# A change to a kernel

A Trainium2 kernel in raw Bass. Each change is traced through the code before it is run; then its result is given, and at the end why.

## The inputs

From the reference program:

~~~python
kernel_name = 'mk_cond_resid_d4_seqx_r4_aca9e0'
~~~

The reference program's inputs, by name, type and shape:

~~~text
x: float32 [64, 64, 512]
itok_B_1_198: int32 [64]
itok_B_0_7: int32 [64]
fside_8xS_0: float32 [8, 64]
L0_cond_weights: float32 [200, 64, 64]
L1_cond_weights: float32 [8, 64, 64]
L2_cond_weights: float32 [8, 64, 64]
L3_cond_Wg: float32 [512, 2048]
L3_cond_Wu: float32 [512, 2048]
L3_cond_Wd: float32 [2048, 512]
L3_cond_Ag: float32 [8, 512, 16]
L3_cond_Bg: float32 [8, 16, 2048]
L3_cond_Au: float32 [8, 512, 16]
L3_cond_Bu: float32 [8, 16, 2048]
L3_cond_Ad: float32 [8, 2048, 16]
L3_cond_Bd: float32 [8, 16, 512]
~~~

## The kernel

This version passes the check below. Parts that the changes do not touch are left out, as marked.

~~~python
from contextlib import ExitStack
import concourse.bass as bass
from concourse import mybir
F32 = mybir.dt.float32
F32R = mybir.dt.float32r
I32 = mybir.dt.int32
U32 = mybir.dt.uint32
ALU = mybir.AluOpType
ACT = mybir.ActivationFunctionType
P = 128
SAMPLES, C, T = 64, 64, 512
ADAPTERS, RANK = 8, 16
HIDDEN = 2048
KC = T // P
BLOCKS = HIDDEN // P
PAIRS = SAMPLES // 2
QUARTERS = 4
QP = PAIRS // QUARTERS
TP = QP // 2
TOK = TP * P
SUPER = BLOCKS // 2
UNITS = BLOCKS + 1
A11, S1, A12, S2, A22_T3, S3, A22 = range(7)
S4 = A22_T3
KH = 2 * TOK
# ... lines 26 to 35 stand in the diff
BDN_AT = 14
# ... lines 37 to 42 stand in the diff
            return ctx.enter_context(nc.sbuf_tensor(name, shape, dt))
        def bank(name):
            return ctx.enter_context(nc.psum_tensor(name, [P, 512], F32))
        def sem(name):
            return ctx.enter_context(nc.semaphore(name))
        xo_hi = sb("xo_hi", [P, 7, KH], F32R)
        xo_lo = sb("xo_lo", [P, 7, KH], F32R)
        acc = sb("acc", [P, 2, QP, T])
# ... lines 51 to 61 stand in the diff
        up0 = sb("up0", [P, TOK])
        up1 = sb("up1", [P, TOK])
        h_hi = sb("h_hi", [P, 2, 2, TOK], F32R)
        h_lo = sb("h_lo", [P, 2, 2, TOK], F32R)
        st_hi = sb("st_hi", [P, 4, WH])
        st_lo = sb("st_lo", [P, 7, WH])
# ... lines 68 to 91 left out
        px = bank("px")
        py = bank("py")
# ... lines 94 to 99 stand in the diff
            return ap.bitcast(F32)
        def part(ap):
            return ap.bitcast(F32R)
# ... lines 103 to 117 left out
        a2_raw = [acc[:, 1, i:i + 2, :].rearrange("p a n -> p (a n)") for i in (0, 6)]
        s_raw = {S1: acc[:, 1, 2:4, :].rearrange("p a n -> p (a n)"), S2: acc[:, 1, 4:6, :].rearrange("p a n -> p (a n)"),
                 S3: vacc[:, :, :].rearrange("p a n -> p (a n)"),
                 S4: wd_raw[:, :, :].rearrange("p a n -> p (a n)")[:, 0:KH]}
        layer_banks = pd + [px, py, pv, pz]
        turn_banks = [py, pv, py, pv]
# ... lines 124 to 131 stand in the diff
        consts = sem("consts")
        pool_step = sem("pool_step")
# ... lines 134 to 144 left out
        pick_made = sem("pick_made")
# ... lines 146 to 156 left out
        o_a2_kept = sem("o_a2_kept")
        o_s1_sum = sem("o_s1_sum")
# ... lines 159 to 166 stand in the diff
        turn_kept = sem("turn_kept")
        s1_summed = sem("s1_summed")
        s2_summed = sem("s2_summed")
        turn_summed = sem("turn_summed")
        turn_hi = sem("turn_hi")
        turn_lo_v = sem("turn_lo_v")
        turn_lo_p = sem("turn_lo_p")
# ... lines 174 to 179 left out
        layer_add = sem("layer_add")
        raw_in = sem("raw_in")
# ... lines 182 to 187 stand in the diff
        b_got_in = [sem(f"b_got_in{t}") for t in range(2)]
        p1_mm = sem("p1_mm")
        p5_mm = sem("p5_mm")
        p6_mm = sem("p6_mm")
        p2_mm = sem("p2_mm")
        p7_mm = sem("p7_mm")
        p3_mm = sem("p3_mm")
        lora22_mm = sem("lora22_mm")
        p4_mm = sem("p4_mm")
        s1_kept = sem("s1_kept")
        s5_kept = sem("s5_kept")
        s2_kept = sem("s2_kept")
        c11_done = sem("c11_done")
        u3_done = sem("u3_done")
        c12_done = sem("c12_done")
        c22_done = sem("c22_done")
        c21_kept = sem("c21_kept")
        silu0_done = sem("silu0_done")
        h_done = [sem(f"h_done{t}") for t in range(2)]
        h_hi_done = [sem(f"h_hi_done{t}") for t in range(2)]
        h_lo_done = [sem(f"h_lo_done{t}") for t in range(2)]
        down_half = sem("down_half")
        down_mm = sem("down_mm")
        down_add = sem("down_add")
        ua_hi_done = sem("ua_hi_done")
        ua_done = sem("ua_done")
# ... lines 214 to 224 left out
        def phase(q, m, t):
            return q * 2 * SUPER + 2 * m + t
        def blocks_done(q, b):
            return q * BLOCKS + b + 1
# ... lines 229 to 254 left out
        def parts_at(q, b):
            return turn_at(q, b - 1)
        def turns(q, j):
            return TP * q + j + 1
        def piece_at(q, b):
            return b + 2 if q == 0 and b + 2 < PIECES else None
        def piece(k):
            if k == 0:
                return slice(0, 4), slice(0, 2 * BW)
# ... lines 264 to 270 stand in the diff
            return [v[:, 0, :], v[:, 1, :]]
        def st_hi_of(lo):
            if lo == 0:
                return part(st_hi[:, :, :])
            return v[:, :, :].rearrange("p a n -> p (a n)")[:, 0:3 * WH].rearrange("p (k n) -> p k n", k=3)
        @block.sync
        def _(sp):
            def load_x(q, t):
                src = x[16 * q + 8 * t:16 * q + 8 * t + 8].rearrange("(q s) c t -> (s c) q t", s=2)
# ... lines 280 to 284 left out
            def next_weights(n):
                for g in range(4):
                    sp.wait_ge(w_done[g], n + 2)
                load_weights(n + 2)
# ... lines 289 to 302 stand in the diff
                sp.wait_ge(b_lo_done, k + 1)
                for g, st in enumerate((st_hi, st_lo)):
# ... lines 305 to 311 stand in the diff
                    sp.dma_start(xops[g, lo:hi, :, first:first + P].rearrange("k p n -> p k n"),
                                 st[:, :, c * P:(c + 1) * P]).then_inc(xops_out[lo // 4], 16)
            def store_last_pairs():
                q = QUARTERS - 1
                for p in range(TP, QP):
                    first = 2 * (QP * q + p)
# ... lines 318 to 320 left out
            def store_y(q, t):
                first = 16 * q + 8 * t
# ... lines 323 to 325 left out
            sp.dma_start(ints[:, 0, :], subject.partition_broadcast(P)).then_inc(ints_in, 16)
            sp.dma_start(w2_four, w2_rows.rearrange("p (j n) -> p j n", j=TP)).then_inc(e0_in, 16)
            sp.dma_start(w1_four, w1_pairs.rearrange("p (j n) -> p j n", j=TP)).then_inc(e0_in, 16)
# ... lines 329 to 339 stand in the diff
            for g in range(4):
                sp.wait_ge(w_done[g], 1)
# ... lines 342 to 348 stand in the diff
                n = unit(q, b)
                if b == 0 and q:
# ... lines 351 to 356 stand in the diff
                        load_b(k + 1)
                    store_b(k)
                if b == 2 and q + 1 < QUARTERS:
                    sp.wait_ge(p2_mm, n + 1)
# ... lines 361 to 364 left out
                if parts_at(q, b) is not None:
                    j = parts_at(q, b)
                    for done, (lo, hi) in ((turn_lo_v, (0, 4)), (turn_lo_p, (4, 7))):
                        sp.wait_ge(turn_hi, 2 * turns(q, j) - (hi == 4))
                        store_parts(0, j, lo, hi, st_hi_of(lo).bitcast(F32))
                        sp.wait_ge(done, turns(q, j))
                        store_parts(1, j, lo, hi, st_lo[:, lo:hi, :])
                if (q, b) == (0, BDN_AT - 1):
# ... lines 373 to 381 stand in the diff
                    for done, k in ((p1_mm, A11), (p5_mm, S1), (p6_mm, S2), (p2_mm, A12), (p7_mm, S3), (p3_mm, S4),
                                    (p4_mm, A22)):
# ... lines 384 to 401 stand in the diff
            chain = [0]
# ... lines 403 to 441 left out
            def down_low(n):
                gp.wait_ge(dn_hi_done, n + 1)
                low(wd_lo[:, n % 2, :], wd_raw[:, n % 2, :], wd_hi[:, n % 2, :]).then_inc(dn_done, 1)
            def h_low(q, b, t):
                gp.wait_ge(h_hi_done[t], blocks_done(q, b))
                low(h_lo[:, t, b % 2, :], (g1 if t else g0)[:, :], h_hi[:, t, b % 2, :]).then_inc(h_lo_done[t], 1)
            for q, b in units():
# ... lines 449 to 451 left out
                if (q, b) == (0, BDN_AT):
                    gp.wait_ge(bdn_hi_done, 1)
                    low(bdn_lo[:, :], st_lo[:, 0:2, :].rearrange("p k n -> p (k n)"), bdn_hi[:, :]
# ... lines 455 to 485 stand in the diff
            def copy(dst, src):
                return act.activation(dst, src, ACT.Copy)
# ... lines 488 to 501 stand in the diff
            act.dma_start(ints[:, 1, :], adapter.partition_broadcast(P)).then_inc(ints_in, 16)
# ... lines 503 to 523 left out
            def keep_s1(n):
                act.wait_ge(p1_mm, n + 1)
                copy(g0[:, :], px[:, :]).then_inc(s1_kept, 1)
            def keep_s5(n):
                act.wait_ge(p5_mm, n + 1)
                copy(up1[:, :], py[:, :]).then_inc(s5_kept, 1)
# ... lines 530 to 545 stand in the diff
                    act.wait_ge(bdown_mm, q * QP + TP * t)
                copy(v_parts(q, t)[0], vacc[:, t, :]).then_inc(v_hi_done, 1)
            def ua_high(q, t, m):
                src = ((g0, up0), (g1, up1))[t][m]
                if q:
                    act.wait_ge(down_mm, 5 * (phase(q - 1, SUPER - 1, t) + 1))
                if (t, m) == (0, 0):
                    act.wait_ge(c11_done, unit(q, -1) + 1)
                elif (t, m) == (0, 1):
                    act.wait_ge(c12_done, unit(q, -1) + 1)
                elif (t, m) == (1, 0):
                    act.wait_ge(c21_kept, unit(q, -1) + 1)
# ... lines 558 to 600 stand in the diff
                    act.wait_ge(turn_mm, turns(q, j))
                    if turns(q, j) > 1:
# ... lines 603 to 610 stand in the diff
                if piece_at(q, b) is not None:
                    b_high(piece_at(q, b))
                if (q, b) == (0, BDN_AT):
                    act.wait_ge(bdn_in, 16)
                    copy(bdn_hi[:, :], st_lo[:, 0:2, :].rearrange("p k n -> p (k n)")).then_inc(bdn_hi_done, 1)
                j = parts_at(q, b)
                if j is not None:
                    act.wait_ge(turn_summed, turns(q, j))
# ... lines 619 to 625 stand in the diff
                    act.activation(g0[:, :], g0[:, :], ACT.Silu).then_inc(silu0_done, 1)
                else:
                    ua_high(q, 0, 0)
                i = pair_at(q, b)
                if i is not None:
                    pair = PAIR_ORDER[i]
# ... lines 632 to 638 stand in the diff
                    if b < 2:
                        act.wait_ge(sel_mm, q * QP + TP)
                    else:
                        act.wait_ge(down_mm, 5 * (phase(q, b // 2 - 1, 0) + 1))
# ... lines 643 to 647 left out
                if b >= 0:
                    if b == 0:
                        act.wait_ge(ua_done, 4 * q + 4)
                    else:
                        act.wait_ge(h_lo_done[1], blocks_done(q, b - 1))
                    act.activation(g1[:, :], px[:, :], ACT.Silu).then_inc(c21_kept, 1)
                else:
# ... lines 655 to 661 stand in the diff
                    if b < 2:
                        act.wait_ge(sel_mm, (q + 1) * QP)
                    elif b % 2 == 0:
                        act.wait_ge(down_half, phase(q, b // 2 - 1, 1) + 1)
# ... lines 666 to 675 left out
        def _(dve):
# ... lines 677 to 717 left out
            def tables():
                link(dve.memset(pattern[:, :, :], 0.0))
                for part in range(2):
                    for term in (part, part + 2):
                        dve.tensor_scalar(pattern[:, part, term * RANK:(term + 1) * RANK], r_int2[:, :],
# ... lines 723 to 737 stand in the diff
                dve.tensor_tensor(to(3), raw_w(1), to(1), ALU.subtract).then_inc(t_done, 1)
            def weights_low(n, g):
                lo, hi = GROUPS[g]
                src = w_raw[:, :, g, :] if g < 3 else w_raw[:, 1:2, 3, :]
                dve.wait_ge(w_hi_done[g], n + 1)
                dve.tensor_tensor(wg_lo[:, lo:hi, :], src, wg_hi[:, lo:hi, :], ALU.subtract).then_inc(w_done[g], 1)
# ... lines 744 to 748 left out
            def o_combine(t):
                dve.wait_ge(of_mm, t + 1)
                dve.tensor_tensor(f_four[t], four((pv, py)[t][:, :]), eb_four[t], ALU.add).then_inc(of_add, 1)
# ... lines 752 to 759 stand in the diff
                for j in range(TP):
                    p = q * QP + TP * t + j
                    if p >= TP:
                        dve.wait_ge(sel_mm, p - TP + 1)
                    dve.tensor_tensor(
                        sel[:, j],
                        pattern[:, :, :].unsqueeze(2).to_broadcast([P, 2, 2, 4 * RANK]),
                        onehot[:, 2 * p:2 * p + 2].unsqueeze(1).unsqueeze(3).to_broadcast([P, 2, 2, 4 * RANK]),
                        ALU.mult).then_inc(sel_done, 1)
# ... lines 769 to 807 left out
            for j in range(TP):
                dve.wait_ge(o_a1_hi, j + 1)
                ins = dve.tensor_tensor(
                    xo_lo[:, A11:A12 + 1:2, :].rearrange("p k (c n) -> p k c n", c=2)[:, :, :, j * P:(j + 1) * P],
                    pd[j][:, :].rearrange("p (k c n) -> p k c n", k=2, c=2),
# ... lines 813 to 820 stand in the diff
            dve.wait_ge(o_s1_sum, 2)
            for j in range(TP):
                dve.tensor_tensor(of_pair(s_raw[S2], j), of_pair(s_raw[S1], j), chunks(pd[j][:, 0:WH]), ALU.subtract
                                  ).then_inc(o_s2_sum, 1)
            o_low(S1, s_raw[S1])
            dve.wait_ge(e_out, 2 * 16)
            for j in range(TP):
                dve.tensor_tensor(of_pair(s_raw[S3], j), chunks(pd[j][:, 0:WH]), of_pair(a2_raw[0], j), ALU.subtract
                                  ).then_inc(o_s3_sum, 1)
            o_low(S2, s_raw[S2])
            dve.wait_ge(o_s2_sum, TP)
            for j in range(TP):
# ... lines 833 to 840 stand in the diff
                dve.wait_ge(turn_kept, g)
                dve.tensor_tensor(a(S1), st_a21[:, :], a(A22), ALU.add).then_inc(s1_summed, 1)
                dve.tensor_tensor(a(S3), a(A11), st_a21[:, :], ALU.subtract)
# ... lines 844 to 846 left out
                dve.tensor_tensor(a(S4), a(A12), a(S2), ALU.subtract).then_inc(turn_summed, 1)
            def token_low(q, j):
# ... lines 849 to 854 stand in the diff
                    dve.wait_ge(down_mm, 5 * d + r + 1)
# ... lines 856 to 868 left out
            def v_mask(q, t):
                first = 2 * (q * QP + TP * t)
# ... lines 871 to 875 left out
            def v_low(q, t):
                dve.wait_ge(v_hi_done, 2 * q + t + 1)
                hi, lo = v_parts(q, t)
                dve.tensor_tensor(lo, vacc[:, t, :], hi, ALU.subtract).then_inc(v_done, 1)
            def finish(q, t, pairs=range(TP)):
                for j in pairs:
                    dve.wait_ge(bdown_mm, q * QP + TP * t + j + 1)
                    dst = acc[:, q % 2, TP * t + j, :]
                    dve.tensor_tensor(dst, finish_bank(q, t, j)[:, :], dst, ALU.add).then_inc(y_add, 1)
            def ua_low(q, t, m, nth):
# ... lines 886 to 891 stand in the diff
                    dve.tensor_tensor(
                        u[:, m, t * TOK:(t + 1) * TOK].rearrange("p (j s c) -> p j s c", j=TP, s=2),
# ... lines 894 to 911 stand in the diff
                    e = made(q, i)
                    dve.wait_ge(e_mm, e)
                    if e > 1:
# ... lines 915 to 945 stand in the diff
                    dve.tensor_tensor(g0[:, :], g0[:, :], up0[:, :], ALU.mult).then_inc(h_done[0], 1)
# ... lines 947 to 970 stand in the diff
                    if last:
                        v_low(q, phase_at[2])
                if b == BLOCKS - 1 and q + 1 < QUARTERS:
# ... lines 974 to 979 left out
        def _(pe):
# ... lines 981 to 1002 left out
            def turn(par, t, j, psum):
                for c in range(KC):
# ... lines 1005 to 1022 stand in the diff
                        if half == 0 and j == 0 and layer:
                            pe.wait_ge(layer_add, layer)
                        if half == 0 and j in (1, 3) and turned:
# ... lines 1026 to 1032 left out
                        else:
                            ins = split_product(pd[j][:, :], [s[:, j * P:(j + 1) * P] for s in hs],
                                                [w[:, half, 0:T] for w in (wd_hi, wd_lo)],
                                                start=(half == 0), stop=(half == 1))
                        if half:
                            ins.then_inc(down_mm, 1)
# ... lines 1039 to 1045 stand in the diff
                        for part, ua in enumerate((h_hi, h_lo)):
                            ins = pe.matmul(psum[:, j * P:(j + 1) * P],
                                            sel[:, j, part].rearrange("p s e -> p (s e)"),
                                            ua[:, t, m, j * P:(j + 1) * P], start=(part == 0), stop=(part == 1))
                    ins.then_inc(sel_mm, 1)
            def finish(q, t):
                pe.wait_ge(v_done, 2 * q + t + 1)
                vs = v_parts(q, t)
                for j in range(TP):
                    cols = slice(j * P, (j + 1) * P)
                    if t and q + 1 < QUARTERS:
                        pe.wait_ge(y_add, q * QP + j + 1)
                    elif t:
                        pe.wait_ge(down_add, added(phase(q, SUPER - 1, 1), j))
                    elif q + 1 == QUARTERS and j == TP - 1:
                        pe.wait_ge(y_add, q * QP + 1)
                    for i, (vp, w) in enumerate(((vs[0], bdn_hi), (vs[0], bdn_lo), (vs[1], bdn_hi))):
                        ins = pe.matmul(finish_bank(q, t, j)[:, :], vp[:, cols], w[:, :], start=(i == 0), stop=(i == 2))
                    ins.then_inc(bdown_mm, 1)
# ... lines 1065 to 1113 left out
            for q, b in units():
# ... lines 1115 to 1118 left out
                first = n == 0
# ... lines 1120 to 1126 stand in the diff
                    pe.wait_ge(o_layer_a, TP + 1)
                if adapters:
# ... lines 1129 to 1147 left out
                if j is not None:
                    pe.wait_ge(layer_add, made(q, 2 * j + 1))
                    pe.wait_ge(down_add, 5 * phases_before(q, b))
                    turn((q + 1) % 2, 0, j, pd[1])
# ... lines 1152 to 1158 stand in the diff
                product(px, S2, False, True).then_inc(p6_mm, 1)
                if i is not None:
# ... lines 1161 to 1164 left out
                if not first:
# ... lines 1166 to 1172 left out
                    ins = product(pz, A12, True, True)
                    if not adapters:
                        pe.wait_ge(b_got_in[0], (q * SUPER + b // 2 + 1) * TP * 16)
# ... lines 1176 to 1182 stand in the diff
                product(px, S3, False, True).then_inc(p7_mm, 1)
                if i is not None:
# ... lines 1185 to 1199 left out
                ins.then_inc(p3_mm, 1)
                if not adapters:
                    pe.wait_ge(c11_done, n + 1)
# ... lines 1203 to 1209 stand in the diff
                ins = product(px, A22, False, True)
                if not adapters:
                    ins = lora(px, b, 0, 1)
# ... lines 1213 to 1287 left out
~~~

## The check

Each version is built for the chip and then run in the instruction-level simulator with its race detector on. The run must end, and the outputs must be finite and agree with the reference within bounds. A version can fail by a data race, a semaphore race, a deadlock, NaN or inf, wrong values, a read of memory that it has not written, or a refusal by the build. The simulator fills memory that was never written with NaN and refuses most reads of bytes that still belong to an earlier tile.

## Change 1, to the kernel above

~~~diff
--- before.py
+++ after.py
@@ -26,10 +26,12 @@
 WH = 2 * P
 DOWN_COLS = T + P
 GROUPS = ((0, 2), (2, 4), (4, 6), (6, 7))
+HIGH_ORDER = (S1, A22, S2, S3, S4)
+LOW_ORDER = (S1, S2, S3, S4, A22)
 PAIR_ORDER = (0, 4, 1, 5, 2, 6, 3, 7)
 PAIRS_FROM = 3
 TURNS_FROM = 5
-WARM_UP = (8, 1, 9, 4)
+WARM_UP = (14, 4, 9, 4)
 SUBJECTS = 200
 BW = 4 * P
 PIECES = SUPER - 1
@@ -37,6 +39,8 @@
 def cond_resid_kernel(nc, x, subject, adapter, w0_rows, w1_pairs, w2_rows, bias_pairs, w_gu, w_dn, b_rows, bd_rows, out):
     b_table = [nc.dram_tensor(f"b_table{m}", (2 * P, BW), F32).ap() for m in range(SUPER)]
     e_table = nc.dram_tensor("e_table", (2 * ADAPTERS * C, P), F32).ap()
+    wg_parts = nc.dram_tensor("wg_parts", (UNITS, P, 2, 7, WH), F32).ap()
+    wd_parts = nc.dram_tensor("wd_parts", (BLOCKS, P, 2, DOWN_COLS), F32).ap()
     xops = nc.dram_tensor("xops", (2, 7, P, KH), F32).ap()
     with ExitStack() as ctx:
         def sb(name, shape, dt=F32):
@@ -51,11 +55,9 @@
         u = sb("u", [P, 2, 2 * TOK], F32R)
         vacc = sb("vacc", [P, 2, TOK])
         w_raw = sb("w_raw", [P, 2, 4, WH])
-        wg_hi = sb("wg_hi", [P, 7, WH], F32R)
-        wg_lo = sb("wg_lo", [P, 7, WH], F32R)
+        wg = sb("wg", [P, 2, 7, WH], F32R)
         wd_raw = sb("wd_raw", [P, 2, DOWN_COLS])
-        wd_hi = sb("wd_hi", [P, 2, DOWN_COLS], F32R)
-        wd_lo = sb("wd_lo", [P, 2, DOWN_COLS], F32R)
+        wd = sb("wd", [P, 2, 2, DOWN_COLS], F32R)
         b_got = sb("b_got", [P, QP, BW], F32R)
         g0 = sb("g0", [P, TOK])
         g1 = sb("g1", [P, TOK])
@@ -94,6 +96,8 @@
         pz = bank("pz")
         pd = [bank(f"pd{i}") for i in range(4)]
         pv = bank("pv")
+        wg_hi, wg_lo = wg[:, 0], wg[:, 1]
+        wd_hi, wd_lo = wd[:, :, 0], wd[:, :, 1]
         def four(ap):
             return ap.rearrange("p (j n) -> p j n", j=TP)
         def raw(ap):
@@ -124,8 +128,8 @@
         ints_in = sem("ints_in")
         bias_in = sem("bias_in")
         e0_in = sem("e0_in")
-        b_in = [sem(f"b_in{i}") for i in range(PIECES)]
-        b_out = [sem(f"b_out{i}") for i in range(PIECES)]
+        b_in = [sem(f"b_in{i}") for i in range(2)]
+        b_out = [sem(f"b_out{i}") for i in range(2)]
         bdn_in = sem("bdn_in")
         e_out = sem("e_out")
         oe_in = [sem(f"oe_in{i}") for i in range(2)]
@@ -159,8 +163,8 @@
         o_s2_sum = sem("o_s2_sum")
         o_s3_sum = sem("o_s3_sum")
         o_s4_sum = sem("o_s4_sum")
-        o_hi = [sem(f"o_hi{k}") for k in range(7)]
-        o_done = [sem(f"o_done{k}") for k in range(7)]
+        o_hi = sem("o_hi")
+        o_done = sem("o_done")
         x_in = [[sem(f"x_in{p}{t}") for t in range(2)] for p in range(2)]
         y_out = [[sem(f"y_out{p}{t}") for t in range(2)] for p in range(2)]
         turn_mm = sem("turn_mm")
@@ -182,6 +186,10 @@
         t_done = sem("t_done")
         w_hi_done = [sem(f"w_hi_done{g}") for g in range(4)]
         w_done = [sem(f"w_done{g}") for g in range(4)]
+        w_out = [sem(f"w_out{g}") for g in range(4)]
+        w_in = [sem(f"w_in{g}") for g in range(4)]
+        dn_out = [sem(f"dn_out{i}") for i in range(2)]
+        parts_in = [sem(f"parts_in{i}") for i in range(2)]
         dn_in = [sem(f"dn_in{i}") for i in range(2)]
         dn_hi_done = sem("dn_hi_done")
         dn_done = sem("dn_done")
@@ -264,7 +272,9 @@
             first = 2 * (k % 2)
             return slice(first, first + 2), slice((k + 1) * BW, (k + 2) * BW)
         def piece_out(k):
-            return (4 if k == 0 else 2) * 16
+            return 16 * sum(4 if i == 0 else 2 for i in range(k % 2, k + 1, 2))
+        def splits(n):
+            return n + 1 < UNITS
         def v_parts(q, t):
             if q + 1 == QUARTERS:
                 return [u[:, g, t * TOK:(t + 1) * TOK] for g in range(2)]
@@ -289,14 +299,35 @@
             def load_down(n):
                 if n >= 2:
                     sp.wait_ge(dn_done, n - 1)
-                sp.dma_start(wd_raw[:, n % 2, :], w_dn[n % BLOCKS]).then_inc(dn_in[n % 2], 16)
+                sp.dma_start(wd_raw[:, n % 2, :], w_dn[n]).then_inc(dn_in[n % 2], 16)
+            def store_weights(n, g):
+                lo, hi = GROUPS[g]
+                sp.wait_ge(w_done[g], n + 1)
+                sp.dma_start(wg_parts[n, :, :, lo:hi, :], raw(wg[:, :, lo:hi, :])).then_inc(w_out[g], 16)
+            def load_parts(n, g):
+                lo, hi = GROUPS[g]
+                sp.wait_ge((p5_mm, p2_mm, p3_mm, p4_mm)[g], n)
+                sp.dma_start(raw(wg[:, :, lo:hi, :]), wg_parts[n % UNITS, :, :, lo:hi, :]).then_inc(w_in[g], 16)
+            def store_down(b):
+                sp.wait_ge(dn_done, b + 1)
+                sp.dma_start(wd_parts[b], raw(wd[:, b % 2])).then_inc(dn_out[b % 2], 16)
+            def load_down_parts(q, b):
+                d = phase(q, b // 2, 0) - 1
+                for half in range(2):
+                    if q == 1 and b == 0:
+                        sp.wait_ge(dn_out[half], SUPER * 16)
+                    if half:
+                        sp.wait_ge(down_mm, 5 * (d + 1))
+                    else:
+                        sp.wait_ge(down_half, d + 1)
+                    sp.dma_start(raw(wd[:, half]), wd_parts[b + half]).then_inc(parts_in[half], 16)
             def load_b(k):
                 slots, cols = piece(k)
                 for before in range(k):
                     if set(range(7)[piece(before)[0]]) & set(range(7)[slots]):
-                        sp.wait_ge(b_out[before], piece_out(before))
+                        sp.wait_ge(b_out[before % 2], piece_out(before))
                 sp.dma_start(st_lo[:, slots, :].rearrange("p g n -> p (g n)"), b_rows[:, cols]
-                             ).then_inc(b_in[k], 16)
+                             ).then_inc(b_in[k % 2], 16)
             def store_b(k):
                 slots, cols = piece(k)
                 sp.wait_ge(b_hi_done, k + 1)
@@ -305,7 +336,7 @@
                     for m in range(cols.start // BW, cols.stop // BW):
                         first = slots.start + (2 * m if k == 0 else 0)
                         sp.dma_start(b_table[m][g * P:(g + 1) * P, :],
-                                     st[:, first:first + 2, :].rearrange("p g n -> p (g n)")).then_inc(b_out[k], 16)
+                                     st[:, first:first + 2, :].rearrange("p g n -> p (g n)")).then_inc(b_out[k % 2], 16)
             def store_parts(g, j, lo, hi, st):
                 for c in range(2):
                     first = c * TOK + j * P
@@ -329,11 +360,10 @@
             sp.wait_ge(ints_in, 2 * 16)
             sp.wait_ge(e0_in, 2 * 16)
             load_weights(0)
-            sp.wait_ge(pick_made, TP)
             load_x(0, 0)
             load_x(0, 1)
+            load_b(0)
             sp.wait_ge(oe_add, 1)
-            load_b(0)
             for s in range(2):
                 sp.dma_start(e_table[s * ADAPTERS * C:(s + 1) * ADAPTERS * C].rearrange("(j p) n -> p j n", p=P),
                              es_four[:, :, (1 - s) * C:(1 - s) * C + P]).then_inc(e_out, 16)
@@ -342,7 +372,9 @@
             load_weights(1)
             store_b(0)
             load_b(1)
-            sp.wait_ge(o_done[S4], 1)
+            for g in range(4):
+                store_weights(0, g)
+            sp.wait_ge(o_done, LOW_ORDER.index(S4) + 1)
             load_down(0)
             load_down(1)
             for q, b in units():
@@ -351,6 +383,11 @@
                     store_y(q - 1, 0)
                 if b == 1 and q:
                     store_y(q - 1, 1)
+                if q and b % 2 and b > 0:
+                    load_down_parts(q, b - 1)
+                parts = not splits(n) and n + 1 < QUARTERS * UNITS
+                if parts and b < BLOCKS - 1:
+                    load_parts(n + 1, 0)
                 k = piece_at(q, b)
                 if k is not None:
                     if k + 1 < PIECES:
@@ -373,9 +410,12 @@
                     for half in range(2):
                         sp.wait_ge(xops_out[half], TP * 64)
                     sp.dma_start(st_lo[:, 0:2, :].rearrange("p k n -> p (k n)"), bd_rows).then_inc(bdn_in, 16)
-                if b >= 1 and b % 2 and b + 1 < BLOCKS:
-                    load_down(blocks_done(q, b))
-                    load_down(blocks_done(q, b) + 1)
+                if q == 0 and b >= 1 and b % 2:
+                    store_down(b - 1)
+                    store_down(b)
+                    if b + 1 < BLOCKS:
+                        load_down(b + 1)
+                        load_down(b + 2)
                 if b == BLOCKS - 1 and q + 1 < QUARTERS:
                     for half in range(2):
                         sp.wait_ge(xops_out[half], TP * (q + 1) * 64)
@@ -384,18 +424,26 @@
                         sp.wait_ge(done, n + 1)
                         for g, xo in enumerate((xo_hi, xo_lo)):
                             sp.dma_start(raw(xo[:, k, :]), xops[g, k]).then_inc(xop_in[k], 16)
-                    next_weights(n)
-                    load_down(blocks_done(q, b))
-                    load_down(blocks_done(q, b) + 1)
-                elif n + 2 < QUARTERS * UNITS:
-                    next_weights(n)
+                        if k in (S1, A12, S4, A22):
+                            g = (S1, A12, S4, A22).index(k)
+                            if q == 0:
+                                sp.wait_ge(w_out[g], UNITS * 16)
+                            load_parts(n + 1, g)
+                elif parts:
+                    for g in range(1, 4):
+                        load_parts(n + 1, g)
+                elif splits(n):
+                    for g in range(4):
+                        store_weights(n + 1, g)
+                    if n + 2 < UNITS:
+                        next_weights(n)
             store_y(QUARTERS - 1, 0)
             store_last_pairs()
             for t in range(2):
                 for half in range(2):
                     sp.wait_ge(y_out[half][t], (1 + TP if t and half == (QUARTERS - 1) % 2 else 2) * 16)
-            for k in range(PIECES):
-                sp.wait_ge(b_out[k], piece_out(k))
+            for k in range(PIECES - 2, PIECES):
+                sp.wait_ge(b_out[k % 2], piece_out(k))
             sp.wait_ge(e_out, 2 * 16)
         @block.gpsimd
         def _(gp):
@@ -455,31 +503,33 @@
                         ).then_inc(bdn_done, 1)
                 if b == -1:
                     continue
-                if b % 2:
-                    down_low(blocks_done(q, b - 2))
-                    down_low(blocks_done(q, b - 1))
+                if b % 2 and q == 0:
+                    down_low(b - 1)
+                    down_low(b)
                 i = pair_at(q, b + 1)
                 if i is not None:
                     gather_pair(q, i)
                 gathers = b % 2 and (q, b) != (QUARTERS - 1, BLOCKS - 1)
                 m, to_q = ((b + 1) // 2, q) if b + 1 < BLOCKS else (0, q + 1)
                 if gathers:
-                    gp.wait_ge(b_out[max(0, m - 1)], piece_out(max(0, m - 1)))
+                    k = max(0, m - 1)
+                    gp.wait_ge(b_out[k % 2], piece_out(k))
                     gp.wait_ge(p3_mm, n + 1)
                     gather_b(to_q, m, 0, range(0, 2))
-                h_low(q, b, 0)
+                if q == 0:
+                    h_low(q, b, 0)
                 j = parts_at(q, b)
-                if j is not None:
+                if j is not None and q == 0:
                     gp.wait_ge(turn_hi, 2 * turns(q, j))
                     low(part(st_lo[:, 4:7, :]), st_lo[:, 4:7, :], st_hi_of(4)).then_inc(turn_lo_p, 1)
                 if gathers:
                     gather_b(to_q, m, 0, range(2, TP))
-                if b == BLOCKS - 1:
+                if b == BLOCKS - 1 and q == 0:
                     h_low(q, b, 1)
                 if gathers:
                     gp.wait_ge(p4_mm, n + 1)
                     gather_b(to_q, m, 1)
-                if b < BLOCKS - 1:
+                if b < BLOCKS - 1 and q == 0:
                     h_low(q, b, 1)
         @block.scalar
         def _(act):
@@ -488,14 +538,18 @@
             def weights_high(n, g):
                 lo, hi = GROUPS[g]
                 act.wait_ge(t_done, 4 * n + (1, 3, 2, 4)[g])
+                if n:
+                    act.wait_ge(w_out[g], n * 16)
                 src = w_raw[:, :, g, :] if g < 3 else w_raw[:, 1:2, 3, :]
                 copy(wg_hi[:, lo:hi, :], src).then_inc(w_hi_done[g], 1)
             def down_high(n):
                 act.wait_ge(dn_in[n % 2], (n // 2 + 1) * 16)
+                if n >= 2:
+                    act.wait_ge(dn_out[n % 2], n // 2 * 16)
                 copy(wd_hi[:, n % 2, :], wd_raw[:, n % 2, :]).then_inc(dn_hi_done, 1)
             def b_high(k):
                 slots, _ = piece(k)
-                act.wait_ge(b_in[k], 16)
+                act.wait_ge(b_in[k % 2], (k // 2 + 1) * 16)
                 copy(part(st_hi[:, slots, :]), st_lo[:, slots, :]).then_inc(b_hi_done, 1)
             def add_bias(dst, psum, pair):
                 return act.activation(dst, psum, ACT.Identity, bias=bias[:, pair:pair + 1])
@@ -530,16 +584,9 @@
             def keep_s2(n):
                 act.wait_ge(p6_mm, n + 1)
                 copy(up0[:, :], px[:, :]).then_inc(s2_kept, 1)
-            for k, summed in ((S1, o_s1_sum), (S2, o_s2_sum), (S3, o_s3_sum), (S4, o_s4_sum)):
+            def sum_high(k, summed):
                 act.wait_ge(summed, 2 if k == S1 else TP)
-                copy(xo_hi[:, k, :], s_raw[k]).then_inc(o_hi[k], 1)
-                if k == S1:
-                    keep_s1(0)
-                    copy(xo_hi[:, A22, :], a2_raw[1]).then_inc(o_hi[A22], 1)
-                if k == S2:
-                    keep_s5(0)
-                if k == S3:
-                    keep_s2(0)
+                copy(xo_hi[:, k, :], s_raw[k]).then_inc(o_hi, 1)
             def v_high(q, t):
                 act.wait_ge(v_masked, 2 * q + t + 1)
                 if q + 1 < QUARTERS:
@@ -558,43 +605,57 @@
                 else:
                     act.wait_ge(u3_done, unit(q, -1) + 1)
                 copy(h_hi[:, t, m, :], src[:, :]).then_inc(ua_hi_done, 1)
-            def down_highs(q, b):
-                B = q * BLOCKS + b - 1
-                d = phase(q, b // 2 - 1, 1) if b > 1 else phase(q - 1, SUPER - 1, 1)
-                if d >= 0:
-                    act.wait_ge(down_half, d + 1)
-                down_high(B)
-                if d >= 0:
-                    act.wait_ge(down_mm, 5 * (d + 1))
-                down_high(B + 1)
+            sum_high(S1, o_s1_sum)
+            keep_s1(0)
+            copy(xo_hi[:, A22, :], a2_raw[1]).then_inc(o_hi, 1)
+            sum_high(S2, o_s2_sum)
+            keep_s5(0)
+            sum_high(S3, o_s3_sum)
+            weights_high(1, 0)
+            sum_high(S4, o_s4_sum)
+            keep_s2(0)
+            ua_high(0, 0, 0)
+            act.wait_ge(p2_mm, 1)
+            weights_high(1, 1)
+            b_high(1)
+            ua_high(0, 1, 1)
+            ua_high(0, 0, 1)
+            weights_high(1, 2)
+            act.wait_ge(p4_mm, 1)
+            copy(g1[:, :], px[:, :]).then_inc(c21_kept, 1)
+            ua_high(0, 1, 0)
+            weights_high(1, 3)
             for q, b in units():
                 n = unit(q, b)
-                last = n + 1 == QUARTERS * UNITS
-                if b % 2 and b > 1:
-                    down_highs(q, b)
+                if n == 0:
+                    continue
+                if b % 2 and b > 1 and q == 0:
+                    d = phase(q, b // 2 - 1, 1)
+                    act.wait_ge(down_half, d + 1)
+                    down_high(b - 1)
+                    act.wait_ge(down_mm, 5 * (d + 1))
+                    down_high(b)
                 if b == -1 and q:
                     v_high(q - 1, 0)
                 if b == 0:
                     act.wait_ge(ua_done, 4 * q + 2)
-                elif n:
+                else:
                     act.wait_ge(h_lo_done[0], blocks_done(q, b - 1))
-                if n:
-                    keep_s1(n)
+                keep_s1(n)
                 if b == 0:
                     act.wait_ge(ua_done, 4 * q + 4)
-                elif n:
+                else:
                     act.wait_ge(h_done[1], blocks_done(q, b - 1))
-                if n:
-                    keep_s5(n)
-                if not last and b > 1:
+                keep_s5(n)
+                if splits(n) and b > 1:
                     weights_high(n + 1, 0)
-                if b != 0 and n:
+                if b != 0:
                     act.wait_ge(h_done[0], blocks_done(q, b - 1))
-                if n:
-                    keep_s2(n)
-                if b == 1:
-                    down_highs(q, b)
-                if not last and b <= 1:
+                keep_s2(n)
+                if (q, b) == (0, 1):
+                    down_high(0)
+                    down_high(1)
+                if splits(n) and b <= 1:
                     weights_high(n + 1, 0)
                 j = turn_at(q, b)
                 if j is not None:
@@ -603,8 +664,8 @@
                         for half in range(2):
                             act.wait_ge(xops_out[half], (turns(q, j) - 1) * 64)
                     if (q, j) == (0, 0):
-                        for k in range(PIECES):
-                            act.wait_ge(b_out[k], piece_out(k))
+                        for k in range(PIECES - 2, PIECES):
+                            act.wait_ge(b_out[k % 2], piece_out(k))
                     copy(st_lo[:, A11:A12 + 1:2, :], pd[1][:, :].rearrange("p (k n) -> p k n", k=2))
                     copy(st_a21[:, :], pd[3][:, 0:WH])
                     copy(st_lo[:, A22, :], pd[3][:, WH:2 * WH]).then_inc(turn_kept, 1)
@@ -619,7 +680,7 @@
                     copy(st_hi_of(0), st_lo[:, 0:4, :]).then_inc(turn_hi, 1)
                     copy(st_hi_of(4), st_lo[:, 4:7, :]).then_inc(turn_hi, 1)
                 act.wait_ge(p2_mm, n + 1)
-                if not last:
+                if splits(n):
                     weights_high(n + 1, 1)
                 if b >= 0:
                     act.wait_ge(c11_done, n + 1)
@@ -632,7 +693,7 @@
                     act.wait_ge(layer_mm, made(q, i))
                     add_bias(acc[:, (q + 1) % 2, pair, :], pd[0][:, :], (q + 1) * QP + pair).then_inc(layer_add, 1)
                 act.wait_ge(p3_mm, n + 1)
-                if not last:
+                if splits(n):
                     weights_high(n + 1, 2)
                 if b >= 0:
                     act.wait_ge(h_done[0], blocks_done(q, b))
@@ -655,7 +716,7 @@
                     if q:
                         act.wait_ge(h_lo_done[1], blocks_done(q, -1))
                     copy(g1[:, :], px[:, :]).then_inc(c21_kept, 1)
-                if not last:
+                if splits(n):
                     weights_high(n + 1, 3)
                 if b >= 0:
                     act.wait_ge(h_done[1], blocks_done(q, b))
@@ -723,15 +784,10 @@
                                           0.0, None, ALU.is_equal)
                 link(dve.tensor_scalar(onehot[:, :], adf[:, :], p_f[:, 0:1], None, ALU.is_equal))
             def sums(n):
-                first_sums(n)
-                second_sums(n)
-            def first_sums(n):
                 raw_w, to = (lambda g: w_raw[:, 0, g, :]), (lambda g: w_raw[:, 1, g, :])
                 dve.wait_ge(raw_in, (n + 1) * 16)
                 dve.tensor_tensor(to(0), raw_w(3), raw_w(0), ALU.subtract).then_inc(t_done, 1)
                 dve.tensor_tensor(to(2), raw_w(2), raw_w(3), ALU.subtract).then_inc(t_done, 1)
-            def second_sums(n):
-                raw_w, to = (lambda g: w_raw[:, 0, g, :]), (lambda g: w_raw[:, 1, g, :])
                 dve.wait_ge(t_done, 4 * n + 1)
                 dve.tensor_tensor(to(1), raw_w(2), to(0), ALU.subtract).then_inc(t_done, 1)
                 dve.wait_ge(t_done, 4 * n + 3)
@@ -752,8 +808,8 @@
             def of_pair(ap, j):
                 return ap.rearrange("p (c n) -> p c n", c=2)[:, :, j * P:(j + 1) * P]
             def o_low(k, src):
-                dve.wait_ge(o_hi[k], 1)
-                dve.tensor_tensor(xo_lo[:, k, :], src, xo_hi[:, k, :], ALU.subtract).then_inc(o_done[k], 1)
+                dve.wait_ge(o_hi, HIGH_ORDER.index(k) + 1)
+                dve.tensor_tensor(xo_lo[:, k, :], src, xo_hi[:, k, :], ALU.subtract).then_inc(o_done, 1)
             def chunks(ap):
                 return ap.rearrange("p (c n) -> p c n", c=2)
             def selectors(q, t):
@@ -813,8 +869,10 @@
                     xo_hi[:, A11:A12 + 1:2, :].rearrange("p k (c n) -> p k c n", c=2)[:, :, :, j * P:(j + 1) * P],
                     ALU.subtract)
             ins.then_inc(o_a1_done, 1)
-            selectors(0, 0)
+            sums(1)
             for i in range(2):
+                if i:
+                    selectors(0, 0)
                 both = [a.rearrange("p (c n) -> p c n", c=2)[:, :, 2 * i * P:2 * (i + 1) * P] for a in (s_raw[S1], *a2_raw)]
                 dve.wait_ge(o_a2_kept, 2 * (i + 1))
                 dve.tensor_tensor(both[0], both[1], both[2], ALU.add).then_inc(o_s1_sum, 1)
@@ -833,8 +891,6 @@
                 dve.tensor_tensor(of_pair(s_raw[S4], j), chunks(pd[j][:, WH:2 * WH]), of_pair(s_raw[S2], j), ALU.subtract
                                   ).then_inc(o_s4_sum, 1)
             o_low(S3, s_raw[S3])
-            o_low(S4, s_raw[S4])
-            o_low(A22, a2_raw[1])
             def token_sums(q, j):
                 a = lambda k: st_lo[:, k, :]
                 g = turns(q, j)
@@ -849,6 +905,10 @@
                 dve.wait_ge(turn_hi, 2 * turns(q, j) - 1)
                 dve.tensor_tensor(part(st_lo[:, 0:4, :]), st_lo[:, 0:4, :], st_hi_of(0), ALU.subtract
                                   ).then_inc(turn_lo_v, 1)
+                if q:
+                    dve.wait_ge(turn_hi, 2 * turns(q, j))
+                    dve.tensor_tensor(part(st_lo[:, 4:7, :]), st_lo[:, 4:7, :], st_hi_of(4), ALU.subtract
+                                      ).then_inc(turn_lo_p, 1)
             def add_down(q, m, t):
                 d = phase(q, m, t)
                 for r, j in enumerate(order(d)):
@@ -886,6 +946,22 @@
                 src = ((g0, up0), (g1, up1))[t][m]
                 dve.wait_ge(ua_hi_done, 4 * q + nth)
                 dve.tensor_tensor(h_lo[:, t, m, :], src[:, :], h_hi[:, t, m, :], ALU.subtract).then_inc(ua_done, 1)
+            def c11(n):
+                dve.wait_ge(p2_mm, n + 1)
+                dve.wait_ge(s1_kept, n + 1)
+                dve.tensor_tensor(g0[:, :], pz[:, :], g0[:, :], ALU.add).then_inc(c11_done, 1)
+            def u3(n):
+                dve.wait_ge(p7_mm, n + 1)
+                dve.wait_ge(s5_kept, n + 1)
+                dve.tensor_tensor(up1[:, :], px[:, :], up1[:, :], ALU.add).then_inc(u3_done, 1)
+            def c12(n):
+                dve.wait_ge(p3_mm, n + 1)
+                dve.wait_ge(s2_kept, n + 1)
+                dve.tensor_tensor(up0[:, :], py[:, :], up0[:, :], ALU.add).then_inc(c12_done, 1)
+            def h_low(q, b, t):
+                dve.wait_ge(h_hi_done[t], blocks_done(q, b))
+                dve.tensor_tensor(h_lo[:, t, b % 2, :], (g1 if t else g0)[:, :], h_hi[:, t, b % 2, :], ALU.subtract
+                                  ).then_inc(h_lo_done[t], 1)
             def select(q, t):
                 dve.wait_ge(sel_mm, q * QP + TP * (t + 1))
                 for m, psum in enumerate(((py, pz), (pd[0], pd[1]))[t]):
@@ -894,18 +970,35 @@
                         psum[:, :].rearrange("p (j s c) -> p j s c", j=TP, s=2),
                         half_mask[:, :].unsqueeze(1).unsqueeze(3).to_broadcast([P, TP, 2, C]),
                         ALU.mult).then_inc(u_done, 1)
+            c11(0)
+            o_low(S4, s_raw[S4])
+            o_low(A22, a2_raw[1])
+            ua_low(0, 0, 0, 1)
+            u3(0)
+            weights_low(1, 0)
+            c12(0)
+            weights_low(1, 1)
+            ua_low(0, 1, 1, 2)
+            ua_low(0, 0, 1, 3)
+            weights_low(1, 2)
+            ua_low(0, 1, 0, 4)
+            select(0, 0)
+            weights_low(1, 3)
+            selectors(0, 1)
             for q, b in units():
                 n = unit(q, b)
                 last = n + 1 == QUARTERS * UNITS
-                if not last and b > 0:
+                if n == 0:
+                    continue
+                if splits(n) and b > 0:
                     sums(n + 1)
                 if parts_at(q, b) is not None:
                     token_sums(q, parts_at(q, b))
-                if b == -1 and q:
+                if b == -1:
                     v_low(q - 1, 0)
                 if b == 0 and q:
                     v_low(q - 1, 1)
-                if not last and b > 0:
+                if splits(n) and b > 0:
                     weights_low(n + 1, 0)
                 i = pair_at(q, b)
                 if i is not None:
@@ -915,31 +1008,24 @@
                         dve.wait_ge(layer_mm, e - 1)
                     dve.tensor_tensor(f_one[:, :], pd[2][:, 0:P], eb_one[:, i % 2, :], ALU.add
                                       ).then_inc(f_done, 1)
-                dve.wait_ge(p2_mm, n + 1)
-                dve.wait_ge(s1_kept, n + 1)
-                dve.tensor_tensor(g0[:, :], pz[:, :], g0[:, :], ALU.add).then_inc(c11_done, 1)
-                if not last and b <= 0:
-                    first_sums(n + 1)
-                behind = b <= 0 or parts_at(q, b) is not None
-                if not last and not behind:
+                c11(n)
+                behind = b == 0 or parts_at(q, b) is not None
+                if splits(n) and b == 0:
+                    sums(n + 1)
+                if splits(n) and not behind:
                     weights_low(n + 1, 1)
-                dve.wait_ge(p7_mm, n + 1)
-                dve.wait_ge(s5_kept, n + 1)
-                dve.tensor_tensor(up1[:, :], px[:, :], up1[:, :], ALU.add).then_inc(u3_done, 1)
-                if not last and b <= 0:
-                    second_sums(n + 1)
+                u3(n)
                 if b == -1:
                     ua_low(q, 0, 0, 1)
                 if b == 0:
                     select(q, 1)
-                if not last and b <= 0:
+                if splits(n) and b == 0:
                     weights_low(n + 1, 0)
-                if not last and behind and b:
+                if splits(n) and behind:
                     weights_low(n + 1, 1)
                 if parts_at(q, b) is not None:
                     token_low(q, parts_at(q, b))
-                dve.wait_ge(p3_mm, n + 1)
-                dve.tensor_tensor(up0[:, :], py[:, :], up0[:, :], ALU.add).then_inc(c12_done, 1)
+                c12(n)
                 if b >= 0:
                     dve.wait_ge(silu0_done, blocks_done(q, b))
                     dve.wait_ge(c12_done, n + 1)
@@ -947,24 +1033,23 @@
                     dve.wait_ge(lora22_mm, blocks_done(q, b))
                     dve.wait_ge(u3_done, n + 1)
                     dve.tensor_tensor(up1[:, :], pz[:, :], up1[:, :], ALU.add).then_inc(c22_done, 1)
-                    if b == 0:
-                        weights_low(n + 1, 1)
-                    if not last:
+                    if splits(n):
                         weights_low(n + 1, 2)
+                    if q:
+                        h_low(q, b, 0)
                     dve.wait_ge(c21_kept, n + 1)
                     dve.wait_ge(c22_done, blocks_done(q, b))
                     dve.tensor_tensor(g1[:, :], g1[:, :], up1[:, :], ALU.mult).then_inc(h_done[1], 1)
-                    if not last:
+                    if splits(n):
                         weights_low(n + 1, 3)
+                    if q:
+                        h_low(q, b, 1)
                 else:
                     ua_low(q, 0, 1, 2)
                     ua_low(q, 1, 1, 3)
-                    weights_low(n + 1, 2)
                     ua_low(q, 1, 0, 4)
                     select(q, 0)
-                    if q:
-                        finish(q - 1, 0)
-                    weights_low(n + 1, 3)
+                    finish(q - 1, 0)
                     selectors(q, 1)
                 for phase_at in down_phases(q, b):
                     add_down(*phase_at)
@@ -1005,18 +1090,26 @@
                     ins = pe.transpose(psum[:, c * P:(c + 1) * P], acc[:, par, TP * t + j, c * P:(c + 1) * P],
                                        ident[:, :])
                 return ins
+            def weights_ready(n, g):
+                if n < UNITS:
+                    pe.wait_ge(w_done[g], n + 1)
+                else:
+                    pe.wait_ge(w_in[g], (n - UNITS + 1) * 16)
             def tokens_ready(q, k):
                 if q:
                     pe.wait_ge(xop_in[k], q * 2 * 16)
                 elif k in (A11, A12):
                     pe.wait_ge(o_a1_done, 1)
                 else:
-                    pe.wait_ge(o_done[k], 1)
+                    pe.wait_ge(o_done, LOW_ORDER.index(k) + 1)
             def down(q, m, t, layer=0, turned=0, finished=0):
                 d = phase(q, m, t)
                 for half in range(2):
                     pe.wait_ge(h_lo_done[t], q * BLOCKS + 2 * m + half + 1)
-                    pe.wait_ge(dn_done, q * BLOCKS + 2 * m + half + 1)
+                    if q == 0:
+                        pe.wait_ge(dn_done, 2 * m + half + 1)
+                    else:
+                        pe.wait_ge(parts_in[half], ((q - 1) * SUPER + m + 1) * 16)
                     for r, j in enumerate(order(d)):
                         if half == 0 and d:
                             pe.wait_ge(down_add, added(d - 1, j))
@@ -1039,7 +1132,7 @@
                         elif r == 4:
                             ins.then_inc(down_half, 1)
             def select(q, t):
-                pe.wait_ge(ua_done, 4 * q + 2 * (t + 1))
+                pe.wait_ge(ua_done, 4 * q + 2 * (t + 1) if q else 3 + t)
                 for j in range(TP):
                     pe.wait_ge(sel_done, q * QP + TP * t + j + 1)
                     for m, psum in enumerate(((py, pz), (pd[0], pd[1]))[t]):
@@ -1120,7 +1213,7 @@
                 if first:
                     for a in range(2):
                         first_turn(a)
-                pe.wait_ge(w_done[0], n + 1)
+                weights_ready(n, 0)
                 if n:
                     pe.wait_ge(c21_kept, n)
                 else:
@@ -1152,7 +1245,7 @@
                     turn((q + 1) % 2, 1, j, pd[3]).then_inc(turn_mm, 1)
                 if first:
                     warm_up(WARM_UP[3], pv)
-                pe.wait_ge(w_done[1], n + 1)
+                weights_ready(n, 1)
                 pe.wait_ge(s1_kept, n + 1)
                 if adapters:
                     tokens_ready(q, S2)
@@ -1176,7 +1269,7 @@
                         pe.wait_ge(u_done, 4 * q + 2)
                         ins = lora(pz, b, 0, 0)
                     ins.then_inc(p2_mm, 1)
-                pe.wait_ge(w_done[2], n + 1)
+                weights_ready(n, 2)
                 pe.wait_ge(s2_kept, n + 1)
                 if adapters:
                     tokens_ready(q, S3)
@@ -1203,7 +1296,7 @@
                     pe.wait_ge(b_got_in[1], (q * SUPER + b // 2 + 1) * TP * 16)
                     pe.wait_ge(u_done, 4 * q + 4)
                     lora(pz, b, 1, 1, start=True).then_inc(lora22_mm, 1)
-                pe.wait_ge(w_done[3], n + 1)
+                weights_ready(n, 3)
                 pe.wait_ge(u3_done, n + 1)
                 if adapters:
                     tokens_ready(q, A22)
~~~

### Trace

1. Hunks in order.
- HIGH_ORDER, LOW_ORDER, WARM_UP; DRAM `wg_parts`, `wd_parts`; `wg`, `wd` merge the hi/lo tensors as views.
- `b_in`, `b_out` become two each; `o_hi`, `o_done` single counters; new `w_out`, `w_in`, `dn_out`, `parts_in`; `piece_out` cumulative; `splits`.
- SP: new `store_weights`, `load_parts`, `store_down`, `load_down_parts`; `pick_made` wait removed; `load_b(0)` moves above the `oe_add` wait; loop reworked.
- Pool: `down_low`, `h_low`, `turn_lo_p` only at q = 0.
- ACT: `w_out`, `dn_out`, `b_in` waits; unit 0 written out; splits only while `splits(n)`.
- DVE: `sums` merged; unit 0 written out; `h_low`, `turn_lo_p` for q ≥ 1; `s2_kept` wait in `c12`.
- PE: `weights_ready`, `parts_in`, `o_done` and `ua_done` counts.

2. Constants and space. BLOCKS 16, SUPER 8, UNITS 17, PIECES 7, TOK 512, WH 256; n = 17q + b + 1, 0..67. `wg` and `wd` hold the same bytes as the tensors they replace. Semaphores: 14 → 4, 14 → 2, plus 12 new, net −10. The new DMAs use `raw(...)` on SBUF and F32 DRAM, so no cast is asked of the SP queue.

3. `b_in`/`b_out` parity. `piece_out`: 64, 32, 96, 64, 128, 96, 160 for k = 0..6. Can `b_out[0] >= 64` be met by piece 2's stores? `store_b(2)` follows `load_b(2)`, whose slots 0:2 overlap piece 0, so SP has already waited on 64. Pieces k and k−2 always share slots, hence a semaphore never carries two pieces in flight. `load_b(2)` behind `b_out[0] >= 64` is behind `b_hi_done >= 1`, which is behind ACT's `b_in[0] >= 16`. The final waits on k = 5, 6 (96, 160) are the totals. Pool at q ≥ 1 waits for values long passed.

4. `o_hi`, `o_done`. ACT increments in the order S1, A22, S2, S3, S4, equal to HIGH_ORDER. DVE calls `o_low` for S1, S2, S3, then after `c11(0)` S4, A22, equal to LOW_ORDER. SP's wait `o_done >= 4` precedes `load_down(0)` into `wd_raw`, which holds `s_raw[S4]`; the count matches S4.

5. Does unit 0 cycle? PE: p1, p2, p5, p6, p7, p3, p4. DVE `c11(0)` needs p2_mm 1 and s1_kept 1, neither needing S4. ACT `weights_high(1, 0)` needs t_done 5 (`sums(1)`, after raw_in 32) and `w_out[0] >= 16`; SP issues `store_weights(0, g)` after `store_b(0)` and `load_b(1)` and before its `o_done` wait. It overwrites slots 0:2 after `keep_s5(0)` saw p5_mm 1. `o_low(S4)` needs o_hi 5, which follows. `ua_high` order (0,0), (1,1), (0,1), (1,0) matches `ua_low` nth 1..4; PE `select(0, 0)` waits 3, covering (0,0) and (0,1); t = 1 waits 4. `weights_high(1, 2)` overwrites slots 4:6 behind `ua_high(0, 0, 1)`, whose `c12_done` follows p3_mm. `selectors(0, 1)` follows `select(0, 0)`. No cycle appears.

6. Early `load_b(0)` writes `st_lo[:, 0:4]` before `oe_add`, and `load_x` loses `pick_made`. Whether the prologue aliases `st_lo` or `acc` lies in lines 103 to 117, left out.

7. Weight stores at q = 0. At n = 0..15 SP stores unit n+1 after `w_done[g] >= n+2`; with unit 0 that is 17 stores, `w_out[g]` = 272 = `UNITS * 16`. ACT's `weights_high(n+1, g)` waits `w_out[g] >= 16(n+1)`, the store of unit n; the next store needs that copy, so one is in flight per semaphore. `next_weights(n)` runs for n ≤ 14, loading up to unit 16; `sums(16)` waits raw_in 272.

8. Weight loads. At (0,15), n = 16, `parts` is true with b = 15, so the xops branch loads unit 17 from `wg_parts[0]` behind `w_out[g] >= 272` and `pX_mm >= 17`. At (1,−1), group 0 loads at the top behind p5_mm 18, groups 1..3 below. PE waits `w_in[g] >= 16(n−16)`: 16 at n = 17, 816 at n = 67. Each load follows the product of the unit before, which followed PE's wait on the previous load. At n = 67 nothing loads.

9. Down weights, q = 0. `store_down(b)` follows `dn_done`; `down_high(n)` waits `dn_out[n%2] >= 16(n//2)`. Eight stores per half give 128 = `SUPER * 16`, awaited before the first read of `wd_parts`. All sixteen blocks are stored by b = 15.

10. Down weights, q ≥ 1. At odd unit b, `load_down_parts(q, b−1)` has m = (b−1)/2, d = phase(q, m, 0) − 1: (1,1) gives 15, (1,3) gives 17, (3,15) gives 61, the same phase the removed `down_highs` awaited at the same unit. `down_half` counts one per phase, `down_mm` five. PE waits 16 at (1,0) and 384 at (3,7). Can SP block PE? At the top of unit n, SP waits for phase (q, m−1, 1). The `wg` weights unit n needs were loaded during n−1. If that phase ran late in unit n, it would still need nothing later from SP, except Pool-free data; previously ACT waited on it before `keep_s1(n)`, which PE's p6 needs, so it precedes p6 of unit n. At b = 1 ACT waited later, on a phase of the previous quarter. No cycle.

11. `h_low` on DVE, q ≥ 1. `h_low(q, b, 0)` waits `h_hi_done[0]`. ACT makes it after p3_mm and `h_done[0]`, with a wait on down phases already needed before. It sits before DVE's `c21_kept` wait; ACT's Silu into `g1` comes after its h_hi copy and does not need later DVE work of unit n. `h_low(q, b, 1)` sits before `add_down` of this unit. ACT's h_hi[1] copy waits `down_half` of (q, b//2−1, 1) for even b; that phase's first half waits `down_add` of phase d−1. If DVE adds d−1 at the end of the same unit b, a cycle forms. `down_phases` is in lines 229 to 254, left out. The printed q = 0 ACT wait at odd unit b+1 on d, and DVE's add of d−1 placed at a unit's end, are consistent with d−1 in unit b−1 and d in unit b: ACT at even b waits `down_mm` for (q, b//2−1, 0) before h_hi[0], yet its blocks b−2, b−1 finish only at the end of b−1. If both phases run in unit b, `add_down(d−1)` would lie behind `h_low(q, b, 1)`; the printed lines do not settle this.

12. Handover of `h_lo_done` from Pool to DVE: DVE's first increment (value 17) follows `h_hi_done` 17, behind ACT's `keep_s1` wait on `h_lo_done[0] >= 16` and the t = 1 wait at b = −1. `turn_lo_p`: DVE's increment at q = 1 follows `turn_hi`, behind ACT's `xops_out` waits that follow Pool's. DVE rewrites `g0` only after `s1_kept`, behind `h_lo_done[0]`.

13. Weighing. Every printed count closes. Open places are step 11 (possible cycle) and step 6 (possible race), both resting on unseen lines. The riskiest new access is the DMA into `wd[:, half]`, closed by the `down_half` and `down_mm` waits; the reload into `wg` is closed by `sp.wait_ge((p5_mm, p2_mm, p3_mm, p4_mm)[g], n)`. The forecast is a pass, with deadlock the next most likely.

Verdict before the run: it passes the check (chance of passing: 60 in 100).

### Result

The version passed the check. It also gave the right result on a Trainium2 chip.

## Why change 1 passed

A near version failed with a data race:

~~~text
RaceCondition: Single-core race (core 0)
READ(h_hi) without proper synchronization with prior op WRITE(h_hi) which is Activation instruction #38, but this READ is only synchronized with Activation instructions through #37.
Prior Instruction I-2419 : ACT Activation wait:S[c12_done]>=1 out=[dt.float32r@h_hi_set+512:[[2048, 128], [1, 512]]] in=[dt.float32@up0_set:[[512, 128], [1, 512]], 0, 1, 0] func=ActivationFunctionType.Copy  update:S[ua_hi_done]++1
[cut]
~~~

From that version to this one:

~~~diff
--- before.py
+++ after.py
@@ -618,4 +618,5 @@
             act.wait_ge(p2_mm, 1)
             weights_high(1, 1)
+            b_high(1)
             ua_high(0, 1, 1)
             ua_high(0, 0, 1)
@@ -1132,5 +1133,5 @@
                             ins.then_inc(down_half, 1)
             def select(q, t):
-                pe.wait_ge(ua_done, 4 * q + 2 * (t + 1))
+                pe.wait_ge(ua_done, 4 * q + 2 * (t + 1) if q else 3 + t)
                 for j in range(TP):
                     pe.wait_ge(sel_done, q * QP + TP * t + j + 1)
~~~

The most fragile place is `select` on PE at q = 0. The written-out unit 0 makes the parts in a new order: `ua_high` and `ua_low` run (t, m) = (0,0), (1,1), (0,1), (1,0), while the loop for q ≥ 1 runs (0,0), (0,1), (1,1), (1,0). `select(0, 0)` reads `ua[:, t, m, ...]` for m = 0 and 1, so it needs the first and third increments of `ua_done`. The line `pe.wait_ge(ua_done, 4 * q + 2 * (t + 1) if q else 3 + t)` waits for 3 at t = 0 and 4 at t = 1.

The near version kept `4 * q + 2 * (t + 1)`, which is 2 and covers only (0,0) and (1,1). In the message, I-2419 waits on `c12_done>=1`, reads `up0` and writes `h_hi_set+512`, which is `h_hi[:, 0, 1, :]`: this is `ua_high(0, 0, 1)`, Activation #38. The reader is ordered only through #37, which fits `ua_high(0, 1, 1)`, the copy behind `ua_done` 2. The reader is cut from the message, but the printed code leaves the matmul in `select`: the DVE reader `ua_low(0, 0, 1, 3)` waits for `ua_hi_done` 3, which is the increment of #38 itself. The other line that differs, `b_high(1)`, touches `st_hi` and `st_lo`, not `h_hi`, and adds no wait on PE.

The rule comes from the code: a counted wait covers only the increments issued up to that count. The Trainium skill, "Trainium Architecture — The Big Picture", states that engines synchronize only through semaphores.

The trace in hindsight. Step 5 decided it, matching the new order to the waits 3 and 4, though step 13 ranked other accesses as riskier.

Step 12 is false in "`keep_s1` wait on `h_lo_done[0] >= 16`": at q = 1, b = −1 it is `blocks_done(1, -2)` = 15, and at b = 0 ACT waits on `ua_done`. The handover is closed by `ua_high(1, 0, 0)` waiting `down_mm` 75, behind PE's `h_lo_done[0]` wait of 16 in `down`. For the same reason the last sentence of step 12 holds only for b ≥ 1: at b = −1 the wait before `keep_s1` is one short of the last `h_low` read of `g0`, and the printed lines do not show in full what orders that rewrite.

Steps 6 and 11 rested on left-out lines, as did the placing of the down phases in step 10. The simulator pass settles both doubts for the checker: no race, no cycle.

To carry over. When a loop's first trip is written out in a different order, list the increments of each counting semaphore in the new order and recompute every consumer's threshold from the last item it reads, including consumers on other engines.
